# A change to a kernel

A Trainium2 kernel in Tile for eight cores. Each change is traced through the code before it is run; then its result is given, and at the end why.

## The inputs

From the reference program:

~~~python
kernel_name = 'mk_xattn_ffn_d2_seqx_r8_c8fb27'
~~~

The reference program's inputs, by name, type and shape, before any split over the cores:

~~~text
x: bfloat16 [64, 128, 128]
ctx_1024: bfloat16 [64, 120, 128]
L0_xattn_Wq: bfloat16 [128, 128]
L0_xattn_bq: bfloat16 [128]
L0_xattn_Wkv: bfloat16 [128, 256]
L0_xattn_bkv: bfloat16 [256]
L0_xattn_Wproj: bfloat16 [128, 128]
L0_xattn_bproj: bfloat16 [128]
L0_xattn_gq: bfloat16 [8]
L0_xattn_gk: bfloat16 [8]
L0_ffn_w1: bfloat16 [512, 128]
L0_ffn_conv_w: bfloat16 [512, 1, 3]
L0_ffn_conv_b: bfloat16 [512]
L0_ffn_w2: bfloat16 [128, 512]
L1_xattn_w1_w: bfloat16 [128, 128]
L1_xattn_w1_b: bfloat16 [128]
L1_xattn_w2_w: bfloat16 [128, 256]
L1_xattn_w2_b: bfloat16 [128]
L1_ffn_gate_w: bfloat16 [128, 8]
L1_ffn_Wg: bfloat16 [8, 128, 256]
L1_ffn_Wu: bfloat16 [8, 128, 256]
L1_ffn_Wd: bfloat16 [8, 256, 128]
~~~

## The kernel

This version passes the check below.

~~~python
import numpy as np
import concourse.bass as bass
import concourse.tile as tile
from concourse import mybir
ACT = mybir.ActivationFunctionType
ALU = mybir.AluOpType
AX = mybir.AxisListType
F32 = mybir.dt.float32
BF16 = mybir.dt.bfloat16
I32 = mybir.dt.int32
D = 128
SC = 120
BL = 8
NB = 4
NG = BL // NB
H = 16
HD = 8
HID = 512
E = 8
I2 = 256
MAGIC = 12582912.0
NPE = (4, 8)
SCORE_BOUND = 60.0
def input_shard_spec():
    sh = ("core_a", "core_b", "hbm")
    return {"x": (sh, None, None), "ctx_1024": (sh, None, None)}
def kernel(tc, ins, outs):
    nc = tc.nc
    out = outs[0]
    V, A, P, T = nc.vector, nc.scalar, nc.gpsimd, nc.tensor
    with (
        tc.sbuf_pool(name="const", bufs=1) as cp,
        tc.sbuf_pool(name="work0", bufs=2) as wp0,
        tc.sbuf_pool(name="work1", bufs=2) as wp1,
        tc.psum_pool(name="pmm0", bufs=2) as pmm0,
        tc.psum_pool(name="pmm1", bufs=2) as pmm1,
    ):
        wps, pmms = (wp0, wp1), (pmm0, pmm1)
        last = {}
        def after(inst, *names):
            for n in names:
                if n in last:
                    tc.add_manual_dep(inst.ins, last[n].ins.name, mybir.DependencyInfo(
                        mybir.DependencyClass.NoSync, mybir.DependencyReason.DATA), reason="table order")
            return inst
        def mm(g):
            return pmms[g].tile([128, 512], F32, name=f"mm{g}", tag="mm")
        def mmb(g):
            return pmms[g].tile([128, 1024], BF16, name=f"mmb{g}", tag="mm")
        def bc(ap, shape):
            return ap.broadcast_to(shape)
        nc.scalar.preload_act_table_set("natural_log_exp_and_others")
        ident = cp.tile([128, 128], BF16, name="ident")
        V.memset(ident[:], 1.0)
        P.affine_select(out=ident[:], in_=ident[:], compare_op=ALU.is_equal, fill=0.0,
                        base=0, pattern=[[-1, 128]], channel_multiplier=1)
        xin = cp.tile([128, BL, D], BF16, name="xin")
        xr = ins["x"].rearrange("b s d -> s b d")
        ctx = cp.tile([SC, BL, D], BF16, name="ctx")
        cr = ins["ctx_1024"].rearrange("b s d -> s b d")
        wkv = cp.tile([D, 2 * D], BF16, name="wkv")
        wq = cp.tile([D, D], BF16, name="wq")
        grow = cp.tile([1, 2, HD], BF16, name="grow")
        for i, nm in enumerate(("L0_xattn_gq", "L0_xattn_gk")):
            (nc.sync if i else nc.scalar).dma_start(out=grow[:, i, :], in_=ins[nm][:].unsqueeze(0))
        nc.sync.dma_start(out=xin[:, 0:NB, :], in_=xr[:, 0:NB, :])
        nc.scalar.dma_start(out=wkv[:], in_=ins["L0_xattn_Wkv"][:, :])
        nc.scalar.dma_start(out=ctx[:, 0:NB, :], in_=cr[:, 0:NB, :])
        nc.sync.dma_start(out=wq[:], in_=ins["L0_xattn_Wq"][:, :])
        brow = cp.tile([128, 5 * 512], BF16, name="brow")
        zrow = cp.tile([128, 512], BF16, name="zrow")
        V.memset(zrow[:], 0.0)
        V.memset(brow[:, 0:1536], 0.0)
        onesk = cp.tile([128, 128], BF16, name="onesk")
        V.memset(onesk[:], 0.0)
        V.memset(onesk[0:1, :], 1.0)
        V.memset(brow[:, 1536:2560], 0.0)
        def row(src, n, off, rep):
            nc.gpsimd.dma_start(
                out=brow[0:1, off:off + rep * n].rearrange("p (r n) -> p r n", r=rep),
                in_=src[:].unsqueeze(0).unsqueeze(0).broadcast_to([1, rep, n]),
            )
        row(ins["L0_xattn_bkv"], 256, 512, 2)
        row(ins["L0_xattn_bq"], 128, 0, 4)
        gqk = cp.tile([D, 2], BF16, name="gqk")
        for i, nm in enumerate(("L0_xattn_gq", "L0_xattn_gk")):
            nc.gpsimd.dma_start(
                out=gqk[:, i:i + 1],
                in_=ins[nm][:].unsqueeze(0).broadcast_to([H, HD]).unsqueeze(2),
            )
        hmask = cp.tile([128, 4], F32, name="hmask")
        msrc = np.zeros((128, 4), np.float32)
        for p in range(128):
            msrc[p, (p // HD) % 4] = 1.0
        nc.sync.dma_start(out=hmask[:], in_=nc.inline_tensor(msrc, name="hmask_src")[:, :])
        nc.sync.dma_start(out=xin[:, NB:, :], in_=xr[:, NB:, :])
        nc.scalar.dma_start(out=ctx[:, NB:, :], in_=cr[:, NB:, :])
        row(ins["L0_xattn_bproj"], 128, 1024, 4)
        row(ins["L0_ffn_conv_b"], 512, 1536, 1)
        row(ins["L1_xattn_w2_b"], 128, 2048, 4)
        bq4, bkv2, bproj4, convb, w2b4 = (brow[:, i * 512:(i + 1) * 512] for i in range(5))
        w1 = cp.tile([128, 4, D], BF16, name="w1")
        nc.sync.dma_start(out=w1[:], in_=ins["L0_ffn_w1"].rearrange("(c h) d -> h c d", h=128))
        wproj = cp.tile([D, D], BF16, name="wproj")
        nc.sync.dma_start(out=wproj[:], in_=ins["L0_xattn_Wproj"][:, :])
        w2 = cp.tile([128, HID], BF16, name="w2")
        nc.sync.dma_start(out=w2[:], in_=ins["L0_ffn_w2"][:, :])
        cw = cp.tile([128, 4, 3], BF16, name="cw")
        nc.sync.dma_start(out=cw[:], in_=ins["L0_ffn_conv_w"].rearrange("(c h) o k -> h c (o k)", h=128))
        l1w1 = cp.tile([D, D], BF16, name="l1w1")
        nc.sync.dma_start(out=l1w1[:], in_=ins["L1_xattn_w1_w"][:, :])
        l1b1 = cp.tile([D, 1], BF16, name="l1b1")
        nc.gpsimd.dma_start(out=l1b1[:], in_=ins["L1_xattn_w1_b"][:].unsqueeze(1))
        l1w2 = cp.tile([D, 2 * D], BF16, name="l1w2")
        nc.sync.dma_start(out=l1w2[:], in_=ins["L1_xattn_w2_w"][:, :])
        gw = cp.tile([D, E], BF16, name="gw")
        nc.sync.dma_start(out=gw[:], in_=ins["L1_ffn_gate_w"][:, :])
        selsrc = np.zeros((128, 4, 128), np.float32)
        for t in range(128):
            for k in range(2):
                selsrc[t, (t % 2) * 2 + k, 64 * k + t // 2] = 1.0
        sel32 = cp.tile([128, 4, 128], F32, name="sel32")
        nc.sync.dma_start(out=sel32[:], in_=nc.inline_tensor(selsrc.reshape(128, 512), name="sel_src")[:, :]
                          .rearrange("p (a b) -> p a b", a=4))
        wg = cp.tile([D, E, I2], BF16, name="wg")
        nc.sync.dma_start(out=wg[:], in_=ins["L1_ffn_Wg"].rearrange("e d i -> d e i"))
        wu = cp.tile([D, E, I2], BF16, name="wu")
        nc.sync.dma_start(out=wu[:], in_=ins["L1_ffn_Wu"].rearrange("e d i -> d e i"))
        wd = cp.tile([128, E, 2, D], BF16, name="wd")
        nc.sync.dma_start(out=wd[:], in_=ins["L1_ffn_Wd"].rearrange("e (c i) d -> i e c d", i=128))
        onesf = cp.tile([128, 128], F32, name="onesf")
        P.memset(onesf[:], 1.0)
        gvec = cp.tile([D, 1], F32, name="gvec")
        P.tensor_scalar(gvec[:], gqk[:, 0:1], float(1.0 / np.sqrt(HD)), None, op0=ALU.mult)
        P.tensor_tensor(out=gvec[:], in0=gvec[:], in1=gqk[:, 1:2], op=ALU.mult)
        vaug = cp.tile([SC, BL, H, HD + 1], BF16, name="vaug")
        P.memset(vaug[:, :, :, HD:HD + 1], 1.0)
        xqT = cp.tile([128, BL, 130], BF16, name="xqT")
        P.memset(xqT[:, :, 0:130:129], 0.0)
        sel = cp.tile([128, 4, 128], BF16, name="sel")
        esel = cp.tile([128, E, 128], BF16, name="esel")
        P.memset(esel[:], 1.0)
        P.affine_select(out=esel[:], in_=esel[:], compare_op=ALU.is_equal, fill=0.0,
                        base=0, pattern=[[-1, E], [0, 128]], channel_multiplier=1)
        gprod = cp.tile([1, HD], F32, name="gprod")
        V.scalar_tensor_tensor(out=gprod[:], in0=grow[:, 0, :], scalar=float(np.sqrt(HD)), in1=grow[:, 1, :],
                               op0=ALU.mult, op1=ALU.mult)
        bound = cp.tile([1, 1], F32, name="bound")
        V.tensor_reduce(out=bound[:], in_=gprod[:], axis=AX.X, op=ALU.max, apply_absolute_value=True)
        warm = mm(1)
        for _ in range(9):
            T.matmul(warm[:], lhsT=zrow[:, 0:128], rhs=zrow[:], start=True, stop=True)
        bound_reg = nc.values_load(bound[:].bitcast(I32))
        mhalf = cp.tile([128, NB], F32, name="mhalf")
        P.memset(mhalf[:], -0.5)
        magic = cp.tile([128, 1], F32, name="magic")
        V.memset(magic[:], MAGIC)
        epsc = cp.tile([128, 2], F32, name="epsc")
        V.memset(epsc[:, 0:1], 1e-5)
        V.memset(epsc[:, 1:2], 1e-6)
        def rsqrt_act(g, dst, src, ei, scale, n):
            p = dst.shape[0]
            t = wps[g].tile([128, 64], F32, name="rs_l", bufs=2)[:p, 0:n]
            A.activation(out=t, in_=src, func=ACT.Ln, bias=epsc[:p, ei:ei + 1], scale=scale)
            return A.activation(out=dst, in_=t, func=ACT.Exp, scale=-0.5)
        def ln_stats(g, xs, act=False):
            st = wps[g].tile([128, NB, 6], F32, name="ln_st")
            mv = wps[g].tile([128, NB, 2], F32, name="ln_mv")
            rstd = wps[g].tile([128, NB], F32, name="ln_rstd")
            for b in range(NB):
                V.bn_stats(out=st[:, b, :], in_=xs[:, b, :])
            for b in range(NB):
                V.bn_aggr(out=mv[:, b, :], in_=st[:, b, :])
            if act:
                rsqrt_act(g, rstd[:], mv[:, :, 1], 0, 1.0, NB)
            else:
                P.tensor_scalar(rstd[:], mv[:, :, 1], 1e-5, None, op0=ALU.add)
                P.tensor_tensor(out=rstd[:], in0=rstd[:], in1=mhalf[:], op=ALU.pow)
            return mv, rstd
        def ln_transposed(g, xs, name, first=False):
            mv, rstd = ln_stats(g, xs, first)
            xn = wps[g].tile([128, NB, D], BF16, name="xn", bufs=1)
            for b in range(NB):
                (P if b == NB - 1 and not first else V).tensor_scalar(xn[:, b, :], xs[:, b, :], mv[:, b, 0:1], rstd[:, b:b + 1],
                                                        op0=ALU.subtract, op1=ALU.mult)
            xnT = wps[g].tile([128, NB * 128], BF16, name=name, bufs=1)
            ps = mmb(g)
            for b in range(NB):
                T.transpose(ps[:, b * 128:(b + 1) * 128], xn[:, b, :], ident[:])
            cpy = (V.tensor_copy if first and g else A.copy)(out=xnT[:], in_=ps[:, 0:NB * 128])
            if first and g == 0:
                last["xnT"] = cpy
            return xnT
        ctxT = cp.tile([128, BL, SC], BF16, name="ctxT")
        KT = cp.tile([128, BL, SC], BF16, name="KT")
        kk = cp.tile([128, BL, SC], BF16, name="kk")
        cb = cp.tile([128, BL, SC], BF16, name="cb")
        P.memset(cb[:], 0.0)
        gTs = [cp.tile([128, NB * 128], BF16, name=f"gT{g}") for g in range(NG)]
        for gt in gTs:
            P.memset(gt[:], 0.0)
        cv = cp.tile([SC, BL, D], BF16, name="cv")
        def fl(t, g):
            return t[:, g * NB:(g + 1) * NB, :].rearrange("p b s -> p (b s)")
        def context(g):
            bs = range(g * NB, (g + 1) * NB)
            if g == 0:
                pt = psc[0].tile([128, 2, 1024], BF16, name="pt", tag="sc")
                pkk = psc[0].tile([128, 2, 512], F32, name="pkk", tag="sc")
            ps = pt[:, 0] if g == 0 else mmb(g)
            for i, b in enumerate(bs):
                T.transpose(ps[:, i * SC:(i + 1) * SC], ctx[:, b, :], ident[:SC, :SC])
            last["ctxT"] = A.copy(out=fl(ctxT, g), in_=ps[:, 0:NB * SC])
            khat = wps[g].tile([SC, NB, D], BF16, name="khat", bufs=1)
            ss = wps[g].tile([SC, NB * H], F32, name="kss")
            rk = wps[g].tile([SC, NB * H], F32, name="krk")
            pks = []
            for i0 in range(0, NB, 2):
                pk = pkk[:, i0 // 2] if g == 0 else mm(g)
                T.matmul(pk[:SC, :], lhsT=onesk[:, :SC], rhs=bkv2, start=True, stop=False, skip_group_check=True)
                for i in range(2):
                    T.matmul(pk[:SC, i * 256:(i + 1) * 256], lhsT=ctxT[:, g * NB + i0 + i, :], rhs=wkv[:],
                             start=False, stop=True, skip_group_check=True)
                pkv = pk[:SC, :].rearrange("p (b t h d) -> p b t h d", b=2, t=2, h=H)
                pks.append(pkv)
                sq = wps[g].tile([SC, 2, H, HD], F32, name="ksq")
                A.activation(out=sq[:], in_=pkv[:, :, 0], func=ACT.Square)
                A.copy(out=vaug[:, g * NB + i0:g * NB + i0 + 2, :, 0:HD], in_=pkv[:, :, 1])
                V.tensor_reduce(out=ss[:, i0 * H:(i0 + 2) * H], in_=sq[:].rearrange("p b h d -> p (b h) d"),
                                axis=AX.X, op=ALU.add)
            last["krk"] = rsqrt_act(g, rk[:], ss[:], 1, 1.0 / HD, NB * H)
            for i in range(NB):
                V.tensor_tensor(
                    out=khat[:, i, :].rearrange("p (h d) -> p h d", h=H),
                    in0=pks[i // 2][:, i % 2, 0],
                    in1=bc(rk[:, i * H:(i + 1) * H].unsqueeze(2), [SC, H, HD]), op=ALU.mult)
            ps = pt[:, 1] if g == 0 else mmb(g)
            for i, b in enumerate(bs):
                T.transpose(ps[:, i * SC:(i + 1) * SC], khat[:, i, :], ident[:SC, :SC])
            V.tensor_scalar(fl(KT, g), ps[:, 0:NB * SC], gvec[:, 0:1], None, op0=ALU.mult)
        inv_sqrt_d = float(1.0 / np.sqrt(D))
        def context_l1(g, l1w2T):
            bs = range(g * NB, (g + 1) * NB)
            cT = fl(ctxT, g)
            ps = mm(g)
            T.matmul(ps[:, 0:NB * SC], lhsT=l1w1[:], rhs=cT, start=True, stop=True)
            A.activation(out=fl(kk, g), in_=ps[:, 0:NB * SC], func=ACT.Copy, scale=inv_sqrt_d)
            ps = mm(g)
            T.matmul(ps[0:1, 0:NB * SC], lhsT=l1b1[:], rhs=cT, start=True, stop=True)
            A.activation(out=fl(cb, g)[0:1], in_=ps[0:1, 0:NB * SC], func=ACT.Copy, scale=inv_sqrt_d)
            ps = mm(g)
            for i, b in enumerate(bs):
                T.matmul(ps[:SC, i * 128:(i + 1) * 128], lhsT=ctxT[:, b, :], rhs=l1w2T[:, 1, :], start=True, stop=True)
            A.copy(out=fl(cv, g), in_=ps[:SC, 0:512])
        def prep_scales():
            def absmean(w, n, name):
                rs = cp.tile([128, 1], F32, name=name + "_rs")
                junk = wps[1].tile([128, 512], BF16, name="junk", bufs=1)
                after(A.activation(out=junk[:], in_=w, func=ACT.Abs, accum_out=rs[:]), "xnT" if name == "wm1" else "krk")
                ps = psc[0].tile([128, 2, 512], F32, name="wsum", tag="sc")
                T.matmul(ps[:, 0, 0:1], lhsT=onesf[:], rhs=rs[:], start=True, stop=True)
                m = cp.tile([128, 2], F32, name=name + "_m")
                V.tensor_scalar(m[:, 0:1], ps[:, 0, 0:1], 1.0 / n, 1e-5, op0=ALU.mult, op1=ALU.max)
                V.reciprocal(out=m[:, 1:2], in_=m[:, 0:1])
                return m
            w1f = w1[:].rearrange("p c d -> p (c d)")
            wm1 = absmean(w1f, HID * D, "wm1")
            wm2 = absmean(w2[:], HID * D, "wm2")
            return wm1, wm2
        def prep_ternary(wm1, wm2):
            def ternary(eng, w, m, name):
                t = cp.tile([128, 512], F32, name=name + "t")
                i = cp.tile([128, 512], BF16, name=name + "i")
                eng.tensor_scalar(t[:], w, m[:, 1:2], MAGIC, op0=ALU.mult, op1=ALU.add)
                eng.tensor_scalar(t[:], t[:], MAGIC + 1.0, MAGIC - 1.0, op0=ALU.min, op1=ALU.max)
                eng.tensor_scalar(i[:], t[:], MAGIC, None, op0=ALU.subtract)
                return i
            w1f = w1[:].rearrange("p c d -> p (c d)")
            w1i = ternary(V, w1f, wm1, "w1")
            w1j = cp.tile([128, 3, 512], BF16, name="w1j")
            for j in range(3):
                V.tensor_tensor(out=w1j[:, j, :].rearrange("p (c d) -> p c d", c=4), in0=w1i[:].rearrange("p (c d) -> p c d", c=4),
                                in1=bc(cw[:, :, j:j + 1], [128, 4, 128]), op=ALU.mult)
            w2i = ternary(P, w2[:], wm2, "w2")
            return wm1, wm2, w1j, w2i
        def prep_ffn(wm1, wm2, w1j, w2i):
            w1c = cp.tile([128, 3, 512], BF16, name="w1c")
            w2T = cp.tile([128, 4, 128], BF16, name="w2T")
            for src, dst in ((w1j[:, 0, :], w1c[:, 0, :]), (w1j[:, 1, :], w1c[:, 1, :]), (w1j[:, 2, :], w1c[:, 2, :]),
                             (w2i[:], w2T[:].rearrange("p c d -> p (c d)"))):
                ps = mmb(0)
                for c in range(4):
                    T.transpose(ps[:, c * 128:(c + 1) * 128], src[:, c * 128:(c + 1) * 128], ident[:])
                V.tensor_copy(out=dst, in_=ps[:, 0:512])
            return wm1, wm2, w1c, w2T
        def prep_l1():
            g = 1
            l1w2T = cp.tile([128, 2, 128], BF16, name="l1w2T")
            ps = mmb(g)
            for c in range(2):
                T.transpose(ps[:, c * 128:(c + 1) * 128], l1w2[:, c * 128:(c + 1) * 128], ident[:])
            A.copy(out=l1w2T[:].rearrange("p c d -> p (c d)"), in_=ps[:, 0:256])
            P.tensor_copy(out=sel[:], in_=sel32[:])
            return l1w2T
        def l0_q(g, x0):
            pq = mm(g)
            T.matmul(pq[:], lhsT=onesk[:], rhs=bq4, start=True, stop=False, skip_group_check=True)
            xnT = ln_transposed(g, x0, "xnT", True)
            for b in range(NB):
                T.matmul(pq[:, b * 128:(b + 1) * 128], lhsT=xnT[:, b * 128:(b + 1) * 128], rhs=wq[:],
                         start=False, stop=True, skip_group_check=True)
            sq = wps[g].tile([128, NB * 128], F32, name="qsq", bufs=1)
            A.activation(out=sq[:], in_=pq[:], func=ACT.Square)
            ss = wps[g].tile([128, NB * H], F32, name="qss")
            V.tensor_reduce(out=ss[:], in_=sq[:].rearrange("p (n d) -> p n d", d=HD), axis=AX.X, op=ALU.add)
            rq = wps[g].tile([128, NB * H], F32, name="qrq")
            rsqrt_act(g, rq[:], ss[:], 1, 1.0 / HD, NB * H)
            qhat = wps[g].tile([128, NB, D], BF16, name="qhat", bufs=1)
            V.tensor_tensor(
                out=qhat[:].rearrange("p b (h d) -> p (b h) d", h=H),
                in0=pq[:].rearrange("p (n d) -> p n d", d=HD),
                in1=bc(rq[:].unsqueeze(2), [128, NB * H, HD]), op=ALU.mult)
            ps = mmb(g)
            for b in range(NB):
                T.transpose(ps[:, b * 128:(b + 1) * 128], qhat[:, b, :], ident[:])
            qm = wps[g].tile([128, NB, 4, 128], BF16, name="qm", bufs=1)
            pv = ps[:, 0:512].rearrange("p (b s) -> p b s", b=NB)
            for j in range(4):
                if j % 2 and g == 0:
                    A.activation(out=qm[:, :, j, :], in_=pv, func=ACT.Copy, scale=hmask[:, j:j + 1])
                else:
                    V.tensor_scalar(qm[:, :, j, :], pv, hmask[:, j:j + 1], None, op0=ALU.mult)
            return qm
        selm = cp.tile([128, H, SC], BF16, name="selm")
        def prep_selm():
            P.memset(selm[:], 1.0)
            for r in range(0, 128, 32):
                P.affine_select(out=selm[r:r + 32], in_=selm[r:r + 32], compare_op=ALU.is_equal, fill=0.0,
                                base=0, pattern=[[-1, H], [0, SC]], channel_multiplier=1)
        def row_max(g, b, gb, qm):
            nmx = wps[g].tile([128, 4, 32], BF16, name="nmx", bufs=1)
            V.memset(nmx[:], 0.0)
            for r in range(4):
                ps = mm(g)
                for j in range(4):
                    T.matmul(ps[:, j * SC:(j + 1) * SC], lhsT=qm[r * 32:r * 32 + 32, b, j, :],
                             rhs=KT[r * 32:r * 32 + 32, gb, :], start=True, stop=True)
                V.tensor_reduce(out=nmx[:, 0, r * 4:r * 4 + 4], in_=ps[:, 0:4 * SC].rearrange("p (j s) -> p j s", j=4),
                                axis=AX.X, op=ALU.max, negate=True)
            V.tensor_copy(out=nmx[:, 1:4, :], in_=bc(nmx[:, 0:1, :], [128, 3, 32]))
            ps = mmb(g)
            T.transpose(ps[:, 0:128], nmx[:].rearrange("p r k -> p (r k)"), ident[:])
            mT = wps[g].tile([128, 128], BF16, name="mT", bufs=1)
            V.tensor_copy(out=mT[:], in_=ps[:, 0:128])
            return mT
        def l0_attn(g, qm, x0, x1, bounded):
            for b0 in range(0, NB, 2):
                po = mm(g)
                for bi in range(2):
                    b = b0 + bi
                    gb = g * NB + b
                    pT = wps[g].tile([SC, H, 128], BF16, name="pT", tag="big")
                    if not bounded:
                        mT = row_max(g, b, gb, qm)
                    for ih in range(2):
                        sc = psc[0].tile([128, 2, 512], F32, name="sc", tag="sc")
                        for i in range(2):
                            r = (ih * 2 + i) * 32
                            T.matmul(sc[:SC, i, :], lhsT=KT[r:r + 32, gb, :],
                                     rhs=qm[r:r + 32, b].rearrange("p j s -> p (j s)"), start=True, stop=bounded,
                                     skip_group_check=not bounded)
                            if not bounded:
                                for j in range(4):
                                    T.matmul(sc[:SC, i, j * 128:(j + 1) * 128], lhsT=selm[r:r + 32, r // 8 + j, :],
                                             rhs=mT[r:r + 32, :], start=False, stop=(j == 3), skip_group_check=True)
                        last["exp0"] = A.activation(out=pT[:, ih * 8:(ih + 1) * 8, :].rearrange("p h s -> p (h s)"),
                                                    in_=sc[:SC].rearrange("p i n -> p (i n)"), func=ACT.Exp)
                    for h in range(H):
                        o = bi * 144 + h * 9
                        T.matmul(po[:, o:o + 9], lhsT=pT[:, h, :], rhs=vaug[:, gb, h, :], start=True, stop=True)
                pov = po[:, 0:288].rearrange("p (n e) -> p n e", e=9)
                rd = wps[g].tile([128, 2 * H], F32, name="rd")
                V.reciprocal(out=rd[:], in_=pov[:, :, 8])
                o_sb = wps[g].tile([128, 2, D], BF16, name="o_sb")
                V.tensor_tensor(out=o_sb[:].rearrange("p b (h d) -> p (b h) d", h=H), in0=pov[:, :, 0:8],
                                in1=bc(rd[:].unsqueeze(2), [128, 2 * H, HD]), op=ALU.mult)
                pt = mmb(g)
                for bi in range(2):
                    T.transpose(pt[:, bi * 128:(bi + 1) * 128], o_sb[:, bi, :], ident[:])
                oT = wps[g].tile([128, 256], BF16, name="oT")
                V.tensor_copy(out=oT[:], in_=pt[:, 0:256])
                pp = mm(g)
                T.matmul(pp[:, 0:256], lhsT=onesk[:], rhs=bproj4[:, 0:256], start=True, stop=False, skip_group_check=True)
                for bi in range(2):
                    T.matmul(pp[:, bi * 128:(bi + 1) * 128], lhsT=oT[:, bi * 128:(bi + 1) * 128], rhs=wproj[:],
                             start=False, stop=True, skip_group_check=True)
                V.tensor_tensor(out=x1[:, b0:b0 + 2, :].rearrange("p b d -> p (b d)"), in0=pp[:, 0:256],
                                in1=x0[:, b0:b0 + 2, :].rearrange("p b d -> p (b d)"), op=ALU.add)
        def l0_ffn_up(g, x1, wm1, wm2, w1c, w2T):
            mv, rstd = ln_stats(g, x1)
            c = wps[g].tile([128, NB, D], F32, name="xc", bufs=1)
            for b in range(NB):
                if g == 0:
                    V.tensor_scalar(c[:, b, :], x1[:, b, :], mv[:, b, 0:1], -1.0, op0=ALU.subtract, op1=ALU.mult)
                else:
                    A.activation(out=c[:, b, :], in_=x1[:, b, :], func=ACT.Identity, bias=mv[:, b, 0:1], scale=-1.0)
            am = wps[g].tile([128, NB], F32, name="am")
            V.tensor_reduce(out=am[:], in_=c[:], axis=AX.X, op=ALU.max, apply_absolute_value=True)
            V.tensor_tensor(out=am[:], in0=am[:], in1=rstd[:], op=ALU.mult)
            V.tensor_scalar(am[:], am[:], 1e-5, -1.0 / 127.0, op0=ALU.max, op1=ALU.mult)
            qs = wps[g].tile([128, NB, 2], F32, name="qs")
            V.reciprocal(out=qs[:, :, 0], in_=am[:])
            V.tensor_tensor(out=qs[:, :, 0], in0=qs[:, :, 0], in1=rstd[:], op=ALU.mult)
            V.tensor_scalar(qs[:, :, 1], am[:], wm1[:, 0:1], -1.0, op0=ALU.mult, op1=ALU.mult)
            V.tensor_tensor(out=c[:], in0=c[:], in1=bc(qs[:, :, 0:1], [128, NB, D]), op=ALU.mult)
            V.tensor_scalar(c[:], c[:], 127.0, MAGIC, op0=ALU.min, op1=ALU.add)
            xq = wps[g].tile([128, NB, D], BF16, name="xq", bufs=1)
            for b in range(NB):
                V.tensor_scalar(xq[:, b, :], c[:, b, :], MAGIC, qs[:, b, 1:2], op0=ALU.subtract, op1=ALU.mult)
            ps = mmb(g)
            for b in range(NB):
                T.transpose(ps[:, b * 128:(b + 1) * 128], xq[:, b, :], ident[:])
            (V.tensor_copy if g == 0 else A.copy)(out=xqT[:, g * NB:(g + 1) * NB, 1:129], in_=ps[:, 0:512].rearrange("p (b s) -> p b s", b=NB))
            hss = []
            for b0 in range(0, NB, 2):
                hs = wps[g].tile([128, 2, HID], F32, name="hs", tag="big")
                ph = psc[0].tile([128, 2, 512], F32, name="ph", tag="sc")
                for bi in range(2):
                    gb = g * NB + b0 + bi
                    T.matmul(ph[:, bi, :], lhsT=onesk[:], rhs=convb, start=True, stop=False)
                    for j in range(3):
                        T.matmul(ph[:, bi, :], lhsT=xqT[:, gb, j:j + 128], rhs=w1c[:, j, :], start=False, stop=(j == 2))
                    last["silu0"] = after(A.activation(out=hs[:, bi, :], in_=ph[:, bi, :], func=ACT.Silu), "exp0")
                hss.append(hs)
            return hss
        def l0_ffn_down(g, x1, x2, hss, wm1, wm2, w1c, w2T):
            for b0 in range(0, NB, 2):
                hs = hss[b0 // 2]
                a2 = wps[g].tile([128, 2, 3], F32, name="a2")
                V.tensor_reduce(out=a2[:, :, 0], in_=hs[:], axis=AX.X, op=ALU.max, apply_absolute_value=True)
                V.tensor_scalar(a2[:, :, 0], a2[:, :, 0], 1e-5, 1.0 / 127.0, op0=ALU.max, op1=ALU.mult)
                V.reciprocal(out=a2[:, :, 1], in_=a2[:, :, 0])
                V.tensor_scalar(a2[:, :, 2], a2[:, :, 0], wm2[:, 0:1], None, op0=ALU.mult)
                for bi in range(2):
                    b = b0 + bi
                    A.activation(out=hs[:, bi, :], in_=hs[:, bi, :], func=ACT.Identity, bias=magic[:, 0:1],
                                 scale=a2[:, bi, 1:2])
                    hq = wps[g].tile([128, HID], BF16, name="hq")
                    V.tensor_scalar(hq[:], hs[:, bi, :], MAGIC, 127.0, op0=ALU.subtract, op1=ALU.min)
                    ps = mmb(g)
                    for cc in range(4):
                        T.transpose(ps[:, cc * 128:(cc + 1) * 128], hq[:, cc * 128:(cc + 1) * 128], ident[:])
                    hqT = wps[g].tile([128, 4, 128], BF16, name="hqT")
                    A.copy(out=hqT[:].rearrange("p c s -> p (c s)"), in_=ps[:, 0:512])
                    py = mm(g)
                    for cc in range(4):
                        T.matmul(py[:, 0:128], lhsT=hqT[:, cc, :], rhs=w2T[:, cc, :], start=(cc == 0), stop=(cc == 3))
                    V.scalar_tensor_tensor(out=x2[:, b, :], in0=py[:, 0:128], scalar=a2[:, bi, 2:3], in1=x1[:, b, :],
                                           op0=ALU.mult, op1=ALU.add)
        def l1_attn(g, x2, x3, l1w2T):
            xnT = ln_transposed(g, x2, "xnT")
            ps = mm(g)
            for b in range(NB):
                gb = g * NB + b
                T.matmul(ps[:, b * SC:(b + 1) * SC], lhsT=xnT[:, b * 128:(b + 1) * 128], rhs=kk[:, gb, :],
                         start=True, stop=False)
                T.matmul(ps[:, b * SC:(b + 1) * SC], lhsT=onesk[:], rhs=cb[:, gb, :], start=False, stop=True)
            sv = ps[:, 0:NB * SC].rearrange("p (b s) -> p b s", b=NB)
            nm = wps[g].tile([128, NB], F32, name="nm")
            V.tensor_reduce(out=nm[:], in_=sv, axis=AX.X, op=ALU.max, negate=True)
            pr = wps[g].tile([128, NB, SC], BF16, name="pr", bufs=1)
            sm = wps[g].tile([128, NB], F32, name="sm")
            for b in range(NB):
                last[f"exp1_{g}"] = after(
                    A.activation(out=pr[:, b, :], in_=sv[:, b, :], func=ACT.Exp, bias=nm[:, b:b + 1],
                                 accum_out=sm[:, b:b + 1]), "silu0")
            V.reciprocal(out=sm[:], in_=sm[:])
            prn = wps[g].tile([128, NB, SC], BF16, name="prn", bufs=1)
            for b in range(NB):
                V.tensor_scalar(prn[:, b, :], pr[:, b, :], sm[:, b:b + 1], None, op0=ALU.mult)
            ps = mmb(g)
            for b in range(NB):
                T.transpose(ps[:SC, b * 128:(b + 1) * 128], prn[:, b, :], ident[:])
            prT = wps[g].tile([SC, NB * 128], BF16, name="prT", bufs=1)
            A.copy(out=prT[:], in_=ps[:SC, 0:512])
            po = mm(g)
            T.matmul(po[:], lhsT=onesk[:], rhs=w2b4, start=True, stop=False, skip_group_check=True)
            for b in range(NB):
                gb = g * NB + b
                sl_ = slice(b * 128, (b + 1) * 128)
                T.matmul(po[:, sl_], lhsT=xnT[:, sl_], rhs=l1w2T[:, 0, :], start=False, stop=False, skip_group_check=True)
                T.matmul(po[:, sl_], lhsT=prT[:, sl_], rhs=cv[:, gb, :], start=False, stop=True, skip_group_check=True)
            V.tensor_tensor(out=x3[:].rearrange("p b d -> p (b d)"), in0=po[:],
                            in1=x2[:].rearrange("p b d -> p (b d)"), op=ALU.add)
        def moe_pre(g, x3):
            xnT = ln_transposed(g, x3, "xnTm")
            pl = mm(g)
            for b in range(NB):
                T.matmul(pl[:, b * E:(b + 1) * E], lhsT=xnT[:, b * 128:(b + 1) * 128], rhs=gw[:], start=True, stop=True)
            lv = pl[:, 0:NB * E].rearrange("p (b e) -> p b e", b=NB)
            mx = wps[g].tile([128, NB], F32, name="mx")
            V.tensor_reduce(out=mx[:], in_=lv, axis=AX.X, op=ALU.max)
            ex = wps[g].tile([128, NB, E], F32, name="ex")
            V.tensor_tensor(out=ex[:], in0=lv, in1=bc(mx[:].unsqueeze(2), [128, NB, E]), op=ALU.subtract)
            A.activation(out=ex[:], in_=ex[:], func=ACT.Tanh, scale=0.5)
            rx = wps[g].tile([128, NB, E], F32, name="rx")
            V.tensor_scalar(rx[:], ex[:], -1.0, 1.0, op0=ALU.mult, op1=ALU.add)
            V.reciprocal(out=rx[:], in_=rx[:])
            V.scalar_tensor_tensor(out=ex[:], in0=ex[:], scalar=1.0, in1=rx[:], op0=ALU.add, op1=ALU.mult)
            V.tensor_reduce(out=mx[:], in_=ex[:], axis=AX.X, op=ALU.add)
            V.reciprocal(out=mx[:], in_=mx[:])
            gt = wps[g].tile([128, NB, E], BF16, name="gt")
            V.tensor_tensor(out=gt[:], in0=ex[:], in1=bc(mx[:].unsqueeze(2), [128, NB, E]), op=ALU.mult)
            ps = mmb(g)
            for b in range(NB):
                T.transpose(ps[:E, b * 128:(b + 1) * 128], gt[:, b, :], ident[:])
            gT = gTs[g]
            V.tensor_copy(out=gT[0:E, :], in_=ps[:E, 0:512])
            return xnT, gT
        gdram = nc.dram_tensor("gate_rows", [NG, E, NB * 128], BF16)
        gbc = cp.tile([128, E, NB * 128], BF16, name="gbc")
        def moe_gated(g, pgu, xnT, gT):
            xg = cp.tile([128, E, NB * 128], BF16, name=f"xg{g}")
            npe = NPE[g]
            if npe < E:
                nc.sync.dma_start(out=gdram[g, npe:E, :], in_=gT[npe:E, :])
            for e in range(npe, E, 2):
                nc.sync.dma_start(out=gbc[:, e:e + 2, :], in_=gdram[g, e:e + 2, :].partition_broadcast(128))
            for e in range(E):
                if e >= npe:
                    (P if e % 2 else V).tensor_tensor(out=xg[:, e, :], in0=gbc[:, e, :], in1=xnT[:], op=ALU.mult)
                    continue
                ps = pgu.tile([128, 512], F32, name="gbp", tag="gu") if g == 0 else mm(g)
                T.matmul(ps[:], lhsT=esel[:, e, :], rhs=gT[:], start=True, stop=True)
                if e % 2 == 0:
                    V.tensor_tensor(out=xg[:, e, :], in0=ps[:], in1=xnT[:], op=ALU.mult)
                else:
                    gb = wps[g].tile([128, 512], BF16, name="gb")
                    A.copy(out=gb[:], in_=ps[:])
                    P.tensor_tensor(out=xg[:, e, :], in0=gb[:], in1=xnT[:], op=ALU.mult)
            return xnT, xg
        def moe(g, pgu, xnT, xg, x3, y_out):
            py = mm(g)
            for q in range(2):
                for j in range(2):
                    o = (q * 2 + j) * 128
                    for k in range(2):
                        T.matmul(py[:, o:o + 128], lhsT=sel[:, j * 2 + k, :], rhs=x3[:, q * 2 + k, :],
                                 start=(o == 0 and k == 0), stop=False, skip_group_check=True)
            for e in range(E):
                for c in range(2):
                    if g == 1 and (e * 2 + c) % 3 == 2:
                        pg, pu = mm(0)[:], mm(0)[:]
                    else:
                        pg, pu = (pgu.tile([128, 512], F32, name="gu", tag="gu")[:] for _ in range(2))
                    T.matmul(pg, lhsT=wg[:, e, c * 128:(c + 1) * 128], rhs=xnT[:], start=True, stop=True)
                    T.matmul(pu, lhsT=wu[:, e, c * 128:(c + 1) * 128], rhs=xg[:, e, :], start=True, stop=True)
                    s = wps[g].tile([128, 512], BF16, name="s", bufs=3)
                    after(A.activation(out=s[:], in_=pg, func=ACT.Silu), "exp1_1")
                    hh = wps[g].tile([128, 512], BF16, name="hh", bufs=3)
                    if (e * 2 + c) % 4 == 3:
                        ub = wps[g].tile([128, 512], BF16, name="gb")
                        A.copy(out=ub[:], in_=pu)
                        P.tensor_tensor(out=hh[:], in0=ub[:], in1=s[:], op=ALU.mult)
                    else:
                        V.tensor_tensor(out=hh[:], in0=pu, in1=s[:], op=ALU.mult)
                    for q in range(2):
                        for j in range(2):
                            o = (q * 2 + j) * 128
                            T.matmul(py[:, o:o + 128], lhsT=hh[:, q * 256 + j:(q + 1) * 256:2], rhs=wd[:, e, c, :],
                                     start=False, stop=(e == E - 1 and c == 1), skip_group_check=True)
            V.tensor_copy(out=y_out, in_=py[:])
        def moe_pair(g, q, pgu, xnT, xg, x3, y_out):
            ts = slice(q * 256, (q + 1) * 256)
            py = mm(g)
            for j in range(2):
                for k in range(2):
                    T.matmul(py[:, j * 128:(j + 1) * 128], lhsT=sel[:, j * 2 + k, :], rhs=x3[:, q * 2 + k, :],
                             start=(j == 0 and k == 0), stop=False, skip_group_check=True)
            for e in range(E):
                for c in range(2):
                    if (e * 2 + c) % 3 == 2:
                        gu = mm(0)
                    else:
                        gu = pgu.tile([128, 512], F32, name="gu", tag="gu")
                    ws = slice(c * 128, (c + 1) * 128)
                    T.matmul(gu[:, 0:256], lhsT=wg[:, e, ws], rhs=xnT[:, ts], start=True, stop=False, skip_group_check=True)
                    T.matmul(gu[:, 256:512], lhsT=wu[:, e, ws], rhs=xg[:, e, ts], start=False, stop=True, skip_group_check=True)
                    s = wps[g].tile([128, 256], BF16, name="sh", bufs=4)
                    after(A.activation(out=s[:], in_=gu[:, 0:256], func=ACT.Silu), "exp1_1")
                    hh = wps[g].tile([128, 256], BF16, name="hhh", bufs=4)
                    V.tensor_tensor(out=hh[:], in0=gu[:, 256:512], in1=s[:], op=ALU.mult)
                    for j in range(2):
                        T.matmul(py[:, j * 128:(j + 1) * 128], lhsT=hh[:, j:256:2], rhs=wd[:, e, c, :],
                                 start=False, stop=(e == E - 1 and c == 1), skip_group_check=True)
            V.tensor_copy(out=y_out, in_=py[:, 0:256])
        x1 = cp.tile([128, BL, D], F32, name="x1")
        x2 = cp.tile([128, BL, D], F32, name="x2")
        x3 = cp.tile([128, BL, D], BF16, name="x3")
        def sl(t, g):
            return t[:, g * NB:(g + 1) * NB, :]
        psc = [None]
        def forward(bounded):
            with tc.block(schedule_with_timeline_sim=True):
                with tc.psum_pool(name="psc", bufs=2) as psc[0]:
                    last.clear()
                    if not bounded:
                        prep_selm()
                    qms = [l0_q(0, sl(xin, 0))]
                    context(0)
                    wsc = prep_scales()
                    context(1)
                    qms.append(l0_q(1, sl(xin, 1)))
                    wsc = prep_ternary(*wsc)
                    l0_attn(0, qms[0], sl(xin, 0), sl(x1, 0), bounded)
                    l0_attn(1, qms[1], sl(xin, 1), sl(x1, 1), bounded)
                    ffnw = prep_ffn(*wsc)
                    hss = l0_ffn_up(0, sl(x1, 0), *ffnw)
                    l1w2T = prep_l1()
                    context_l1(0, l1w2T)
                    l0_ffn_down(0, sl(x1, 0), sl(x2, 0), hss, *ffnw)
                    hss = l0_ffn_up(1, sl(x1, 1), *ffnw)
                with tc.psum_pool(name="pgu", bufs=4, reuse_waits="tile") as pgu:
                    l1_attn(0, sl(x2, 0), sl(x3, 0), l1w2T)
                    l0_ffn_down(1, sl(x1, 1), sl(x2, 1), hss, *ffnw)
                    context_l1(1, l1w2T)
                    g0 = moe_pre(0, sl(x3, 0))
                    l1_attn(1, sl(x2, 1), sl(x3, 1), l1w2T)
                    pre = [moe_gated(0, pgu, *g0)]
                    g1 = moe_pre(1, sl(x3, 1))
                    pre.append(moe_gated(1, pgu, *g1))
                    ov = out.rearrange("(r g q) s d -> g r (q s) d", r=8, g=NG, q=4).rearrange("g r (q p j) d -> g r p q (j d)", q=2, j=2)
                    for g, q in ((0, None), (1, 0), (1, 1)):
                        w = NB * 128 if q is None else 256
                        yo = cp.tile([128, w], BF16, name=f"yo{g}{q}")
                        if q is None:
                            moe(g, pgu, *pre[g], sl(x3, g), yo[:])
                        else:
                            moe_pair(g, q, pgu, *pre[g], sl(x3, g), yo[:])
                        ev = cp.tile([128, 8, w], BF16, name=f"ev{g}{q}")
                        with tc.collective(replica_groups=[list(range(8))], shared_outs=[ev[:]], sems=1) as cc:
                            (recv,) = cc.sems
                            inc = cc.remote_dma_broadcast_einops(ev[:], yo[:], remote_sem=recv, repeat="R p f -> S p R f")
                            cc.wait_inc(recv, inc, acquire=[ev[:]])
                        if q is None:
                            for r in range(8):
                                nc.sync.dma_start(out=ov[g, r], in_=ev[:, r, :].rearrange("p (q n) -> p q n", q=2))
                        else:
                            for r in range(0, 8, 2):
                                eng = nc.sync if r % 4 == 0 or q == 0 else nc.scalar
                                eng.dma_start(out=ov[g, r:r + 2, :, q, :].rearrange("r p n -> p r n"), in_=ev[:, r:r + 2, :])
        with tc.If(bound_reg < int(np.float32(SCORE_BOUND).view(np.int32))) as small:
            forward(True)
        with small.Else():
            forward(False)
~~~

## The check

Each version is built for the chip and then run in the instruction-level simulator with its race detector on. The run must end, and the outputs must be finite and agree with the reference within bounds. A version can fail by a data race, a semaphore race, a deadlock, NaN or inf, wrong values, a read of memory that it has not written, or a refusal by the build. The simulator fills memory that was never written with NaN and refuses most reads of bytes that still belong to an earlier tile. Tile gives a tile its slot at its first write; tiles of one tag take their slots in the order in which the code first writes them, while other ready work may be reordered; a deadlock over slots is found when the kernel is built.

## Change 1, to the kernel above

~~~diff
--- before.py
+++ after.py
@@ -43,6 +43,9 @@
                     tc.add_manual_dep(inst.ins, last[n].ins.name, mybir.DependencyInfo(
                         mybir.DependencyClass.NoSync, mybir.DependencyReason.DATA), reason="table order")
             return inst
+        def load_table(func, *names):
+            with tc.high_priority():
+                return after(A.activation(out=warm[:], in_=magic[:], func=func), *names)
         def mm(g):
             return pmms[g].tile([128, 512], F32, name=f"mm{g}", tag="mm")
         def mmb(g):
@@ -155,6 +158,7 @@
         P.memset(mhalf[:], -0.5)
         magic = cp.tile([128, 1], F32, name="magic")
         V.memset(magic[:], MAGIC)
+        warm = cp.tile([128, 1], F32, name="warm")
         epsc = cp.tile([128, 2], F32, name="epsc")
         V.memset(epsc[:, 0:1], 1e-5)
         V.memset(epsc[:, 1:2], 1e-6)
@@ -398,21 +402,23 @@
                                 in1=x0[:, b0:b0 + 2, :].rearrange("p b d -> p (b d)"), op=ALU.add)
         def l0_ffn_up(g, x1, wm1, wm2, w1c, w2T):
             mv, rstd = ln_stats(g, x1)
+            rng = wps[g].tile([128, 2, NB], F32, name="rng")
+            for b0 in range(0, NB, 2):
+                V.tensor_reduce(out=rng[:, 0, b0:b0 + 2], in_=x1[:, b0:b0 + 2, :], axis=AX.X, op=ALU.max)
+                V.tensor_reduce(out=rng[:, 1, b0:b0 + 2], in_=x1[:, b0:b0 + 2, :], axis=AX.X, op=ALU.min)
             c = wps[g].tile([128, NB, D], F32, name="xc", bufs=1)
-            for b in range(NB):
-                if g == 0:
-                    V.tensor_scalar(c[:, b, :], x1[:, b, :], mv[:, b, 0:1], -1.0, op0=ALU.subtract, op1=ALU.mult)
-                else:
-                    A.activation(out=c[:, b, :], in_=x1[:, b, :], func=ACT.Identity, bias=mv[:, b, 0:1], scale=-1.0)
+            V.tensor_tensor(out=rng[:, 0, :], in0=rng[:, 0, :], in1=mv[:, :, 0], op=ALU.subtract)
+            V.tensor_tensor(out=rng[:, 1, :], in0=mv[:, :, 0], in1=rng[:, 1, :], op=ALU.subtract)
             am = wps[g].tile([128, NB], F32, name="am")
-            V.tensor_reduce(out=am[:], in_=c[:], axis=AX.X, op=ALU.max, apply_absolute_value=True)
+            V.tensor_tensor(out=am[:], in0=rng[:, 0, :], in1=rng[:, 1, :], op=ALU.max)
             V.tensor_tensor(out=am[:], in0=am[:], in1=rstd[:], op=ALU.mult)
-            V.tensor_scalar(am[:], am[:], 1e-5, -1.0 / 127.0, op0=ALU.max, op1=ALU.mult)
+            V.tensor_scalar(am[:], am[:], 1e-5, 1.0 / 127.0, op0=ALU.max, op1=ALU.mult)
             qs = wps[g].tile([128, NB, 2], F32, name="qs")
             V.reciprocal(out=qs[:, :, 0], in_=am[:])
             V.tensor_tensor(out=qs[:, :, 0], in0=qs[:, :, 0], in1=rstd[:], op=ALU.mult)
-            V.tensor_scalar(qs[:, :, 1], am[:], wm1[:, 0:1], -1.0, op0=ALU.mult, op1=ALU.mult)
-            V.tensor_tensor(out=c[:], in0=c[:], in1=bc(qs[:, :, 0:1], [128, NB, D]), op=ALU.mult)
+            V.tensor_scalar(qs[:, :, 1], am[:], wm1[:, 0:1], None, op0=ALU.mult)
+            for b in range(NB):
+                V.tensor_scalar(c[:, b, :], x1[:, b, :], mv[:, b, 0:1], qs[:, b, 0:1], op0=ALU.subtract, op1=ALU.mult)
             V.tensor_scalar(c[:], c[:], 127.0, MAGIC, op0=ALU.min, op1=ALU.add)
             xq = wps[g].tile([128, NB, D], BF16, name="xq", bufs=1)
             for b in range(NB):
@@ -614,18 +620,21 @@
                     wsc = prep_ternary(*wsc)
                     l0_attn(0, qms[0], sl(xin, 0), sl(x1, 0), bounded)
                     l0_attn(1, qms[1], sl(xin, 1), sl(x1, 1), bounded)
+                    load_table(ACT.Silu, "exp0")
                     ffnw = prep_ffn(*wsc)
                     hss = l0_ffn_up(0, sl(x1, 0), *ffnw)
                     l1w2T = prep_l1()
                     context_l1(0, l1w2T)
                     l0_ffn_down(0, sl(x1, 0), sl(x2, 0), hss, *ffnw)
                     hss = l0_ffn_up(1, sl(x1, 1), *ffnw)
+                    load_table(ACT.Exp, "silu0")
                 with tc.psum_pool(name="pgu", bufs=4, reuse_waits="tile") as pgu:
                     l1_attn(0, sl(x2, 0), sl(x3, 0), l1w2T)
                     l0_ffn_down(1, sl(x1, 1), sl(x2, 1), hss, *ffnw)
                     context_l1(1, l1w2T)
                     g0 = moe_pre(0, sl(x3, 0))
                     l1_attn(1, sl(x2, 1), sl(x3, 1), l1w2T)
+                    load_table(ACT.Silu, "exp1_1")
                     pre = [moe_gated(0, pgu, *g0)]
                     g1 = moe_pre(1, sl(x3, 1))
                     pre.append(moe_gated(1, pgu, *g1))
~~~

### Trace

**Step 1. The diff, hunk by hunk.**
- Hunk 1 adds `load_table(func, *names)`. It issues a ScalarE activation from `magic[:]` into `warm[:]` under `tc.high_priority()`, with edges to instructions named in `last`.
- Hunk 2 adds `warm = cp.tile([128, 1], F32, name="warm")`, an SBUF tile. The name `warm` was previously bound to the PSUM tile `mm(1)`.
- Hunk 3 changes `l0_ffn_up`. It adds `rng` [128, 2, NB] F32 with max and min reduces, takes `am` from these, makes the signs of `am` and `qs` positive, and writes `c` in one `tensor_scalar` per b.
- Hunk 4 adds three calls: `load_table(ACT.Silu, "exp0")`, `load_table(ACT.Exp, "silu0")` and `load_table(ACT.Silu, "exp1_1")`.

**Step 2. Which `warm` does the closure see?** The nine warm-up matmuls use `warm[:]` while the name means the PSUM tile. The rebinding to the `cp` tile comes later in the same function, before `forward` is called. A Python closure reads the name at call time, so `load_table` writes the [128, 1] F32 SBUF tile. The matmuls were already issued on the old object. The pool tag differs ("mm" in `pmm1` against "warm" in `cp`), so no slot is shared, and the PSUM bank of the warm-up is not touched.

**Step 3. Is `magic` written before it is read?** `V.memset(magic[:], MAGIC)` writes all 128 partitions and one column before the `tc.If`. All three new activations come inside `forward`. Tile tracks the read after write, and both operands are [128, 1] F32 in SBUF, which ScalarE may read and write. No unwritten byte is read.

**Step 4. Ordering of the three activations.** They all write `warm`, on one engine, and Tile orders writes to one tile. Nothing reads `warm`. The key "exp0" is set by `last["exp0"] = A.activation(...)` in `l0_attn`; its last holder is group 1's final Exp, before the first call. "silu0" is last set in `l0_ffn_up(1, ...)`, just before the second call. "exp1_1" is set in `l1_attn(1, ...)`, just before the third. Every edge therefore points from an earlier instruction to a later one, and `last.clear()` at the head of `forward` keeps the two branches apart.

Can a raised priority close a cycle? The predecessors of the first call are `magic`, the edge from "exp0" and, for later calls, the previous write of `warm`. The `cp` tile with `bufs=1` has one allocation, so no slot release is awaited. No printed line makes an earlier instruction wait on these activations, so the graph stays acyclic. The body of `tc.high_priority()` is not printed.

**Step 5. The reduces into `rng`.** For b0 = 0, the input `x1[:, 0:2, :]` is [128, 2, 128] and axis X leaves [128, 2], matching `rng[:, 0, 0:2]`. For b0 = 2 the output is `rng[:, 0, 2:4]`. The same holds for row 1 with min. So all 8 columns are written before the two `tensor_tensor` subtractions. `mv[:, :, 0]` is [128, 4] with step 2, and `rng[:, 0, :]` is [128, 4]; the shapes agree.

The in-place first subtraction reads and writes the same elements at the same addresses. The second writes `rng[:, 1, :]` over its own in1, again element on element. All operands are SBUF and start at partition 0, so the two-input quadrant hazard on VectorE does not arise.

**Step 6. Does the arithmetic still give the same quantization?** Old: c = -(x - m), am = max|c|, then times rstd, clamped at 1e-5 and times -1/127. So am is negative, `qs0 = rstd/am` is negative, and c * qs0 equals (x - m) * rstd * 127 / absmax.

New: am = max(max - m, m - min), which is max|x - m|, then times +1/127. `qs0` is positive and `(x1 - m) * qs0` gives the same value. `qs1` was am * wm1 * -1 with am negative, hence positive; now it is am * wm1 with am positive. The signs agree. Sample: m = 1, x in [-3, 4], max|x - m| = max(3, 4) = 4 both ways. Rounding changes only in the last bits before the MAGIC add.

**Step 7. Is every part of `c` written, and are the scalars legal?** For b = 0..3, `c[:, b, :]` is written whole before `V.tensor_scalar(c[:], c[:], 127.0, MAGIC, ...)`. The two pointer scalars `mv[:, b, 0:1]` and `qs[:, b, 0:1]` are both F32, meeting the Vector engine's same-dtype rule. The group 1 Identity activations are gone; what they did is done by VectorE, and Tile derives the waits from accesses. New SBUF is a few tens of bytes of data per buffer, with no PSUM growth.

**Step 8. What values do the new activations produce?** The input is `magic`, filled with `MAGIC = 12582912.0`. No scale is given, so x stays 12582912.
- First call: Silu(12582912) = 12582912 * sigmoid(12582912) = 12582912, finite.
- Second call: Exp(12582912). The fp32 exponential overflows above about 88.7, so the value written to all 128 elements of `warm` is +inf. The Trainium skill describes exp as overflowing far positive and clamping outside its range; +inf input also maps to +inf.
- Third call: Silu again, overwriting `warm` with 12582912.

Does the infinity reach an output? No line reads `warm`, so `yo` and `ev` are untouched by it. But the second call is a real instruction with an infinite fp32 result in SBUF. Does any printed line prevent it, by a scale, a bias or a small input? The call is `A.activation(out=warm[:], in_=magic[:], func=func)` with none of these. The other Exp inputs are kept small: -0.5 times a Ln, scores below `SCORE_BOUND`, or scores with the row maximum subtracted. This is the only one fed a number of 1.2e7.

**Step 9. Weighing.** Slots, ordering, shapes and quantization arithmetic close. The remaining event is `load_table(ACT.Exp, "silu0")`, which yields inf in either branch and on every schedule, on an intermediate that is never consumed. The failure list counts values that are not finite anywhere in the run only if intermediates are inspected; whether a dead tile is inspected is the one doubt. The forecast is a stop on a non-finite value at this Exp; the outputs themselves would be correct.

Verdict before the run: it produces NaN or inf (chance of passing: 23 in 100).

### Result

The version produced NaN or inf.

~~~text
concourse.bass_interp.WorkerFailure: Worker process crashed during simulation: 1 (exit code 1), 2 (exit code 1), 3 (exit code 1), 4 (exit code 1), 5 (exit code 1), 6 (exit code 1), 7 (exit code 1), 8 (exit code 1)
Worker 1 raised bass_rust.NonfiniteError: dt.float32@magic_204_set:[[1, 128], [1, 1]]_acted has 128 nonfinite elements, 100%
(The other workers' errors are in this exception's `raised`, and on stderr.)
~~~

## Trying a fix

Step 8 found this fault. In the message, `magic_204_set` is the tile `magic` filled by its memset with 12582912.0, `_acted` the activation on it, and [1, 128], [1, 1] with 128 elements its [128, 1] shape: all of Exp's results overflow. A repair can supply an input that every called function maps to a finite value; `epsc[:, 0:1]` holds 1e-5.

~~~diff
--- before.py
+++ after.py
@@ -46,5 +46,5 @@
         def load_table(func, *names):
             with tc.high_priority():
-                return after(A.activation(out=warm[:], in_=magic[:], func=func), *names)
+                return after(A.activation(out=warm[:], in_=epsc[:, 0:1], func=func), *names)
         def mm(g):
             return pmms[g].tile([128, 512], F32, name=f"mm{g}", tag="mm")
~~~

Exp(1e-5) is about 1 and Silu(1e-5) about 5e-6, so all three writes of `warm` are finite. `epsc[:, 0:1]` is a [128, 1] F32 column written over all partitions before the `tc.If`, and no space is added. What remains is a fault that the stop hid: the raised priority against the NoSync edges, or rounding in the new quantization moving a value across a step. The trace found it sound, so a pass is likely. Chance of passing: 88 in 100.

The patched version passed the check.

The run confirms the cause: with `epsc[:, 0:1]` as input the check passes, though nothing was run on a chip. The patch cures the fault, since every value written to `warm` is now finite. It adds no order of its own and gives up no part of the change: the three calls, their edges and the priority stay. No other printed place needs mending. The new quantization was tested only together with the rest.

## Why change 1 failed

The rule that decides the case is the checker's, taken from the message: a nonfinite activation result raises `NonfiniteError`, read or not. The message does not name the function; the arithmetic points to the Exp call. Before the change `magic` served only as the bias of an Identity activation, and no Exp took it as input.

On a chip only the checker objects: no printed line reads `warm`, so the infinity would reach neither `yo` nor `ev` (not run).

The trace in hindsight. The forecast was right, by the right cause, and step 8 decided it. The failing run settles the doubt in step 9, "whether a dead tile is inspected is the one doubt": the activation result is checked although nothing consumes it. Step 4 noted that the body of `tc.high_priority()` is not printed; the failure does not turn on it, and the patched version passes with the priority and the edges in place. Recounted: the rows of `rng` hold 2 times 4, the 8 columns of step 5; the sample in step 6 gives max(3, 4) = 4 both ways; the closure binding in step 2 holds.

To carry over. When a dummy activation is added only to force a table load, evaluate its function at the number its input tile really holds, with the scale and bias given: the simulator rejects a nonfinite activation result even in a tile that nothing reads.
